# Spacer memsets between the GpSimd indirect gathers, with a rotating scratch tile and a semaphore for its reuse

A Trainium2 kernel in raw Bass, reviewed for correctness before it was run.

## The reference

~~~python
import numpy as np
import jax
import jax.numpy as jnp
def _softmax(x, axis=-1):
    return jax.nn.softmax(x, axis=axis)
def _gelu(x):
    return jax.nn.gelu(x, approximate=True)
def _silu(x):
    return jax.nn.silu(x)
def _sigmoid(x):
    return jax.nn.sigmoid(x)
def _layernorm(x, axis=-1, eps=1e-05):
    m = jnp.mean(x, axis=axis, keepdims=True)
    v = jnp.var(x, axis=axis, keepdims=True)
    return (x - m) / jnp.sqrt(v + eps)
def _scatter_add(tgt, idx, src, axis=0):
    return tgt.at[idx].add(src)
def _segment_sum(src, seg, n):
    return jax.ops.segment_sum(src, seg, n)
kernel_name = 'mk_gnn_preln_d1_gnn_r8_d8cb73'
def setup_inputs(seed: int=0):
    np.random.seed(seed)
    _w = jnp.asarray
    def _rec_inputs():
        import jax
        import jax.numpy as jnp
        _gk = jax.random.key(seed)
        x = -0.0001006 + 1 * jax.random.normal(jax.random.fold_in(_gk, 1), (12500, 48), jnp.float32)
        src = jax.random.randint(jax.random.fold_in(_gk, 2), (400000,), 0, 12500, jnp.int32)
        dst = jnp.minimum((12500 * jax.random.uniform(jax.random.fold_in(_gk, 3), (400000,)) ** 2.0).astype(jnp.int32), 99999)
        _o = jnp.argsort(dst, stable=True)
        src = src[_o]
        dst = dst[_o]
        edge_attr_32 = 0.000189758 + 1.00013 * jax.random.normal(jax.random.fold_in(_gk, 11), (400000, 32), jnp.float32)
        return (x, src, dst, edge_attr_32)
    x, src, dst, edge_attr_32 = _rec_inputs()
    def _L0_gnn_setup():
        import jax, jax.numpy as jnp
        import numpy as np
        N_NODES = 12500
        key = jax.random.key(seed)
        k1, k2, k3, k4, k5, k6 = jax.random.split(key, 6)
        node_dim, edge_dim, hidden = (48, 32, 128)
        E = 200000
        x = jax.random.normal(k1, (N_NODES, node_dim), dtype=jnp.float32)
        edge_index = jax.random.randint(k2, (2, E), 0, N_NODES, dtype=jnp.int64)
        edge_attr = jax.random.normal(k3, (E, edge_dim), dtype=jnp.float32)
        in_dim = 2 * node_dim + edge_dim
        s1 = 1.0 / np.sqrt(in_dim)
        s2 = 1.0 / np.sqrt(hidden)
        W1 = jax.random.uniform(k4, (in_dim, hidden), minval=-s1, maxval=s1, dtype=jnp.float32)
        b1 = jax.random.uniform(k5, (hidden,), minval=-s1, maxval=s1, dtype=jnp.float32)
        W2 = jax.random.uniform(k6, (hidden, node_dim), minval=-s2, maxval=s2, dtype=jnp.float32)
        b2 = jnp.zeros((node_dim,), dtype=jnp.float32)
        return {'x': x, 'edge_index': edge_index, 'edge_attr': edge_attr, 'W1': W1, 'b1': b1, 'W2': W2, 'b2': b2}
    _L0_gnn_all = _L0_gnn_setup()
    _L0_gnn_in = {k: v for k, v in _L0_gnn_all.items() if k in ('W1', 'b1', 'W2', 'b2')}
    del _L0_gnn_all
    return {'x': x, 'src': src, 'dst': dst, 'edge_attr_32': edge_attr_32, 'L0_gnn_W1': _L0_gnn_in['W1'], 'L0_gnn_b1': _L0_gnn_in['b1'], 'L0_gnn_W2': _L0_gnn_in['W2'], 'L0_gnn_b2': _L0_gnn_in['b2']}
def reference(x, src, dst, edge_attr_32, L0_gnn_W1, L0_gnn_b1, L0_gnn_W2, L0_gnn_b2):
    import jax
    import jax.numpy as jnp
    def _L0_gnn_ref(x, edge_index, edge_attr, W1, b1, W2, b2):
        import jax, jax.numpy as jnp
        import numpy as np
        N_NODES = 12500
        src, dst = (edge_index[0], edge_index[1])
        x_i = x[dst]
        x_j = x[src]
        tmp = jnp.concatenate([x_i, x_j, edge_attr], axis=1)
        h = jax.nn.relu(tmp @ W1 + b1)
        msg = h @ W2 + b2
        out = jax.ops.segment_sum(msg, dst, num_segments=N_NODES)
        return out
    edge_index = jnp.stack([src, dst])
    h = jnp.maximum(_layernorm(x, axis=-1), 0.0)
    x = x + _L0_gnn_ref(h, edge_index, edge_attr_32, L0_gnn_W1, L0_gnn_b1, L0_gnn_W2, L0_gnn_b2)
    return x
_drawn_inputs = setup_inputs
def setup_inputs(seed=0):
    import zlib
    import numpy as np
    out = dict(_drawn_inputs(seed))
    spreads = {'L0_gnn_b2': (0.0, 0.1)}
    factors = {}
    for name, (base, spread) in spreads.items():
        noise = np.random.default_rng([zlib.crc32(name.encode()), seed]).standard_normal(out[name].shape)
        drawn = base * np.exp(spread * noise) if base else spread * noise
        out[name] = jnp.asarray(drawn.astype(out[name].dtype))
    for name, factor in factors.items():
        out[name] = (out[name] * factor).astype(out[name].dtype)
    return out
~~~

## The kernel before

This version passed the check below.

Parts that the change does not touch are left out, as marked.

~~~python
from contextlib import ExitStack
import concourse.bass as bass
from concourse import mybir
F32 = mybir.dt.float32
I32 = mybir.dt.int32
F32R = mybir.dt.float32r
ALU = mybir.AluOpType
ACT = mybir.ActivationFunctionType
AX = mybir.AxisListType
ds = bass.ds
P = 128
BANK = 512
TILES = 4
SLOTS = 4
WIN = 48
EPS = 1e-5
PAD_NODE = 64
PERIOD = 16
BLOCKS = 9
RUN_PARTS = (6, 5)
RUN_BLOCKS = (5, 4)
PARTS = sum(RUN_PARTS)
LOW_BITS = 12
SPLIT_BITS = 6
WORD_SHIFT = 12
FIELD_SHIFT = 24
FIELD_MARK = 1 << FIELD_SHIFT + SPLIT_BITS - 1
HT_SLOTS = 4
EARLY = 16
EARLY_A = 32
EARLY_B = 8
EARLY_C = 24
FOLD = 4
LEAD = 4
STEP_TILES = (3, 3)
ROUND = len(STEP_TILES)
IDX_SLOTS = 2 * SLOTS
IDX_AHEAD = 3
ROUND_TILES = sum(STEP_TILES)
LEAD_TILES = LEAD // ROUND * ROUND_TILES
GATHER_TILES = PERIOD // ROUND * ROUND_TILES
CYCLE_TILES = GATHER_TILES + TILES
CYCLES = 58
EXTRA = 14
EXTRA_TILES = EXTRA // ROUND * ROUND_TILES
PAD_TILES = 5
COUNT_PIECES = PERIOD
ALL_TILES = EARLY * TILES + LEAD_TILES + CYCLES * CYCLE_TILES - TILES + EXTRA_TILES
def gnn(nc, x_rows, x_main, x_last, x_t, src_t, src_p, dst_t, dst_n, edge_t, w1, b1, w2, b2, out_t):
# ... lines 50 to 67 left out
    last = n_nodes - full * P
    node_tiles = full + 1
    padded = node_tiles * P
    chunk_tiles, units = 14, 7
    chunks = node_tiles // chunk_tiles
    e_row = 64
    k_rows = e_row + edge_feat
    h_rows = 2 * feat + 1
    late = 16
    late_groups = late + 2
    front = n_nodes * 95 // 100
    pieces = 5
    front_piece = front // pieces
    gen_cols, gen_k = 500, 5
    rounds = n_nodes // (gen_cols * gen_k)
    assert hidden == P and 0 < last < P and feat == WIN and k_rows <= P
    assert chunks * chunk_tiles == node_tiles and chunk_tiles == 2 * units
    assert n_tiles == ALL_TILES and cycles > EARLY + 5
    assert BLOCKS * PARTS >= node_tiles and RUN_PARTS[0] * words <= BANK and 2 * runs == PERIOD
    assert sum(RUN_BLOCKS) == BLOCKS
    assert PERIOD == 4 * SLOTS and LEAD == SLOTS and early_tiles == EARLY_A + EARLY_B + EARLY_C
    assert rounds * gen_cols * gen_k == n_nodes and front_piece * pieces == front
    a_table = nc.dram_tensor("a_table", [padded, hidden], F32).ap()
    b_table = nc.dram_tensor("b_table", [padded, hidden], F32).ap()
    dst_row = nc.dram_tensor("dst_row", [P, n_tiles], F32).ap()
    key_row = nc.dram_tensor("key_row", [P, p_cols], F32).ap()
    base_row = nc.dram_tensor("base_row", [1, groups], F32).ap()
    ctx = ExitStack()
    with ctx:
        def sb(name, shape, dt=F32):
            return ctx.enter_context(nc.sbuf_tensor(name, shape, dt))
        def sem(name):
            return ctx.enter_context(nc.semaphore(name))
        nodes = sb("nodes", [P, padded])
        src_sb = sb("src_sb", [P, n_tiles], I32)
        dst_sb = sb("dst_sb", [P, n_tiles], I32)
        dst_rel = sb("dst_rel", [P, n_tiles])
        gath = sb("gath", [P, SLOTS, TILES, hidden])
        lhs = sb("lhs", [k_rows, SLOTS, e_cols])
        rhs = sb("rhs", [k_rows, SLOTS, hidden])
        onehot = sb("onehot", [P, IDX_SLOTS, STEP_TILES[0], WIN])
        deg = sb("deg", [WIN, SLOTS])
        deg_diag = sb("deg_diag", [P, 2, FOLD * WIN])
        sums = sb("sums", [P, FOLD * WIN])
        sums_p = sb("sums_p", [P, WIN])
        idx = sb("idx", [P, IDX_SLOTS, STEP_TILES[0]], I32)
        work = sb("work", [P, node_tiles * feat])
        h_tab = sb("h_tab", [P, BLOCKS * PARTS, words], F32R)
        early_c = sb("early_c", [P, EARLY_C, feat])
        early_stat = sb("early_stat", [P, 5, early_tiles])
        p_hot_sb = sb("p_hot", [P, 2 * chunk_tiles * 2 * feat], F32R)
        early_now = sb("early_now", [P, TILES, feat])
        p_h = sb("p_h", [P, TILES, feat])
        rhs_p = sb("rhs_p", [P, hidden])
        p_b2_deg = sb("p_b2_deg", [P, feat])
        p_deg = sb("p_deg", [P, 1])
        key_sb = sb("key_sb", [P, 3, max(p_cols, chunk_tiles * whole // 2)])
        key_iota = sb("key_iota", [P, BLOCKS])
        part_from = sb("part_from", [P, PARTS + 1])
        sq_sb = sb("sq_sb", [P, 16, feat])
        stat = sb("stat", [P, 5, chunk_tiles])
        ident_r = sb("ident_r", [P, P], F32R)
        h_t = sb("h_t", [h_rows, HT_SLOTS, 2 * P], F32R)
        w_raw = sb("w_raw", [h_rows, 2, hidden])
        w_ab = sb("w_ab", [h_rows, 2, 2, hidden], F32R)
        w2_wide = sb("w2_wide", [hidden, P])
        b2_wide = sb("b2_wide", [P, P])
        ident = sb("ident", [P, P])
        ones_col = sb("ones_col", [P, 1])
        iota_gen = sb("iota_gen", [P, gen_cols])
        iota_part = sb("iota_part", [P, 1])
        base_f = sb("base_f", [1, groups])
        base_i = sb("base_i", [1, groups], I32)
        covered = sb("covered", [P, 1])
        counted = sb("counted", [P, COUNT_PIECES])
        flag = sb("flag", [1, 1], I32)
        late_min = sb("late_min", [1, 2])
        settled = sb("settled", [1, 1], I32)
        gen_idx = sb("gen_idx", [P, 2], I32)
        gen_dst = sb("gen_dst", [P, 2])
        gen_rel = sb("gen_rel", [P, gen_k])
        gen_off = sb("gen_off", [P, gen_k])
        gen_msg = sb("gen_msg", [P, feat])
        w2_sb, b2_bc = w2_wide[:, 0:feat], b2_wide[:, 0:feat]
        out_sb = nodes[0:feat, 0:n_nodes]
        half_stage = chunk_tiles * 2 * hidden
        ab_stage = nodes[:, 0:2 * half_stage].rearrange("p (b j t h) -> p b j t h", b=2, j=chunk_tiles, t=2)
        win_at = 2 * half_stage
        slot_cols = [STEP_TILES[u % ROUND] * P for u in range(SLOTS)]
        slot_at = [win_at + sum(slot_cols[0:u]) for u in range(SLOTS)]
        dst_bc = [nodes[e_row:e_row + WIN, slot_at[u]:slot_at[u] + slot_cols[u]] for u in range(SLOTS)]
        first_at = win_at + sum(slot_cols)
        first_node = nodes[e_row:e_row + WIN, first_at:first_at + groups]
        bc_at = first_at + groups
        base_bc = nodes[:, bc_at:bc_at + groups]
        early_at = bc_at + groups
        early_a = nodes[:, early_at:early_at + EARLY_A * feat].rearrange("p (t f) -> p t f", f=feat)
        gath_cols = gath[:].rearrange("p s t h -> p (s t h)")
        early_b = gath_cols[:, SLOTS * e_cols - EARLY_B * feat:SLOTS * e_cols].rearrange("p (t f) -> p t f", f=feat)
        assert EARLY_B * feat <= e_cols
        pack_low = (key_sb[:, 0:2, :].rearrange("p a c -> p (a c)")[:, 0:chunk_tiles * whole],
                    onehot[:].rearrange("p s t w -> p (s t w)")[:, 0:chunk_tiles * whole])
        spread_i = sq_sb[:].rearrange("p t f -> p (t f)")[:, 0:chunk_tiles * whole].rearrange(
            "p (j w) -> p j w", w=whole).bitcast(I32)
        h_pair = p_hot_sb[:].rearrange("p (b j f) -> p b j f", b=2, j=chunk_tiles)
        early_h = dst_sb[:, 0:early_tiles * feat].bitcast(F32).rearrange("p (t f) -> p t f", f=feat)
        early_parts = ((early_b, 0, EARLY_B), (early_a[:, 0:16, :], EARLY_B, 16), (early_a[:, 16:32, :], EARLY_B + 16, 16),
                       (early_c[:, 0:12, :], EARLY_B + EARLY_A, 12), (early_c[:, 12:24, :], EARLY_B + EARLY_A + 12, 12))
        held = EARLY_B + EARLY_A + 12
        p_dst_bc = nodes[e_row:e_row + WIN, 0:e_cols]
        dst_nat = dst_rel[:]
        gen_oh = h_tab[:].rearrange("p q f -> p (q f)")[:, 0:gen_k * gen_cols].rearrange("p (k c) -> p k c", k=gen_k)
        x_sb = work[:].rearrange("p (j f) -> p j f", f=feat)
        x_sb_i = x_sb.bitcast(I32)
        at = 0
        def part(cols):
            nonlocal at
            at += cols
            assert at <= node_tiles * feat
            return work[:, at - cols:at]
        p_hot = p_hot_sb[:, 0:2 * BLOCKS * P].rearrange("p (b i e) -> p b i e", b=2, i=BLOCKS)
        p_key = part(e_cols)
        assert e_cols <= chunk_tiles * feat
        p_sel = part(2 * PARTS * words).rearrange("p (b w j) -> p b w j", b=2, j=PARTS)
        p_words = part(TILES * words).rearrange("p (t w) -> p t w", t=TILES)
        p_words_i = p_words.bitcast(I32)
        p_low = part(TILES * whole).rearrange("p (t w) -> p t w", t=TILES).bitcast(I32)
        p_bits = part(TILES * whole).rearrange("p (t w) -> p t w", t=TILES).bitcast(I32)
        p_h_i = p_h[:].bitcast(I32)
        p_above = part((PARTS + 1) * TILES).rearrange("p (j t) -> p j t", t=TILES)
        p_mask = part(PARTS * TILES).rearrange("p (j t) -> p j t", t=TILES)
        p_lhs = part(e_cols)
        p_r = part(e_cols).rearrange("p (t h) -> p t h", t=TILES)
        p_onehot = part(TILES * WIN).rearrange("p (t w) -> p t w", t=TILES)
        inside = sq_sb[:].rearrange("p t f -> p (t f)").rearrange("p (b c) -> p b c", b=2)
        gen_z = gath[:, 0, 0, :]
        gen_b = gath[:, 1, 0, :]
        gen_a = gath[:, 2, 0, :]
        gen_zt = gath[:, 3, 0, :]
        ps = ctx.enter_context(nc.psum_tensor("ps", [P, 8, BANK], F32))
        ps_ab = ps[:, 0:4, :].rearrange("p s (j w) -> p s j w", j=2)
        ps_ht = ps[0:2 * feat, 4:6, 0:2 * P]
        ps_z = ps[:, 0:2, :]
        ps_sum = ps[:, 2, 0:FOLD * WIN]
        ps_out = ps[:, 3, 0:FOLD * WIN]
        ps_end = ps[:, 5, 0:FOLD * WIN]
        ps_sum_p = ps[:, 2, FOLD * WIN:(FOLD + 1) * WIN]
        ps_out_p = ps[0:feat, 3, FOLD * WIN:(FOLD + 1) * WIN]
        ps_cov = ps[0:1, 4, 0:1]
        ps_run = ps[:, 4:6, 0:RUN_PARTS[0] * words]
        ps_p = ps[:, 6, :]
        iota_ps = ps[:, 7, 0:WIN]
        key_iota_ps = ps[:, 7, WIN:WIN + BLOCKS]
        stores = ((0, 3), (3, 7))
        store_of = [k for k, (u0, u1) in enumerate(stores) for _ in range(u0, u1)]
        x_first, x_second, x_rest = sem("x_first"), sem("x_second"), sem("x_rest")
        x_tail, xt_in, pads_zero = sem("x_tail"), sem("xt_in"), sem("pads_zero")
        w_in, we_in, w2_in = sem("w_in"), sem("we_in"), sem("w2_in")
        dst_in, dst_nat_in, src_in = sem("dst_in"), sem("dst_nat_in"), sem("src_in")
        dst_float, dst_row_stored = sem("dst_float"), sem("dst_row_stored")
        tail_zero, ident_zero, ident_ready = sem("tail_zero"), sem("ident_zero"), sem("ident_ready")
        ones_ready, iota_ready, iota_copied = sem("ones_ready"), sem("iota_ready"), sem("iota_copied")
        base_step, base_ready, base_stored, base_spread = sem("base_step"), sem("base_ready"), sem("base_stored"), sem("base_spread")
        rel_ready, wide_ready = sem("rel_ready"), sem("wide_ready")
        first_ready, inside_step = sem("first_ready"), sem("inside_step")
        cov_summed, flag_ready = sem("cov_summed"), sem("flag_ready")
        settled_step, settled_ready = sem("settled_step"), sem("settled_ready")
        stat_step, var_ready, std_ready, rstd_ready = sem("stat_step"), sem("var_ready"), sem("std_ready"), sem("rstd_ready")
        h_ready, h_turned, ht_ready = sem("h_ready"), sem("h_turned"), sem("ht_ready")
        prod_ready, ab_ready = sem("prod_ready"), sem("ab_ready")
        b_stored = [[sem(f"b_stored{k}_{b}") for b in range(2)] for k in range(len(stores))]
        a_stored = [[sem(f"a_stored{k}_{b}") for b in range(2)] for k in range(len(stores))]
        idx_ready, hot_ready, hott_ready = sem("idx_ready"), sem("hot_ready"), sem("hott_ready")
        gathered = [sem(f"gathered{u}") for u in range(SLOTS)]
        loaded = [sem(f"loaded{u}") for u in range(SLOTS)]
        dst_loaded = [sem(f"dst_loaded{u}") for u in range(SLOTS)]
        z_lead, z_added, r_ready = sem("z_lead"), sem("z_added"), sem("r_ready")
        summed, sums_copied, b2_ready = sem("summed"), sem("sums_copied"), sem("b2_ready")
        end_folded, out_added = sem("end_folded"), sem("out_added")
        out_stored = sem("out_stored")
        g_idx_in, g_e_in, g_gathered = sem("g_idx_in"), sem("g_e_in"), sem("g_gathered")
        g_z, g_step, g_r, g_turned, g_rt = sem("g_z"), sem("g_step"), sem("g_r"), sem("g_turned"), sem("g_rt")
        g_prod, g_msg, g_hot, g_sum, g_acc = sem("g_prod"), sem("g_msg"), sem("g_hot"), sem("g_sum"), sem("g_acc")
        key_step, key_stored = sem("key_step"), sem("key_stored")
        hi_ready, lo_ready, wide_zero, w_hi_ready, w_lo_ready = sem("hi_ready"), sem("lo_ready"), sem("wide_zero"), sem("w_hi_ready"), sem("w_lo_ready")
        p_key_in, p_loaded, p_dst_in = sem("p_key_in"), sem("p_loaded"), sem("p_dst_in")
        p_hot_ready, p_above_ready, p_mask_ready = sem("p_hot_ready"), sem("p_above_ready"), sem("p_mask_ready")
        p_picked, p_h_ready, p_lhs_ready = sem("p_picked"), sem("p_h_ready"), sem("p_lhs_ready")
        p_dst_hot, p_dst_hot_t, p_r_ready = sem("p_dst_hot"), sem("p_dst_hot_t"), sem("p_r_ready")
        p_b2_ready, p_copied = sem("p_b2_ready"), sem("p_copied")
        p_out_added = sem("p_out_added")
        early_in, early_step, early_var = sem("early_in"), sem("early_step"), sem("early_var")
        early_rows = [sem(f"early_rows{q}") for q in range(5)]
        early_std, early_rstd, early_ready = sem("early_std"), sem("early_rstd"), sem("early_ready")
        early_kept = sem("early_kept")
        pack_step, packed, words_kept = sem("pack_step"), sem("packed"), sem("words_kept")
        ident_copied = sem("ident_copied")
        unpack_step, p_unpacked = sem("unpack_step"), sem("p_unpacked")
        waited = sem("waited")
        a_rows = a_table.rearrange("(j p) h -> p j h", p=P)
        b_rows = b_table.rearrange("(j p) h -> p j h", p=P)
        dst_flat = dst_row.rearrange("p t -> (p t)").unsqueeze(0)
        key_flat = key_row.rearrange("p t -> (p t)").unsqueeze(0)
        def group_of(k, it):
            if k < LEAD:
                return EARLY + k
            k -= LEAD
            c = min(k // PERIOD, cycles - 1)
            return EARLY + LEAD + c * (PERIOD + 1) + k - c * PERIOD + it * (PERIOD + 1)
        def step_tiles(k):
            return STEP_TILES[k % ROUND]
        def within(k):
            return k // ROUND * ROUND_TILES + sum(STEP_TILES[0:k % ROUND])
        def tile_of(k, it):
            if k < LEAD:
                return early_tiles + within(k)
            k -= LEAD
            c = min(k // PERIOD, cycles - 1)
            return early_tiles + LEAD_TILES + c * CYCLE_TILES + within(k - c * PERIOD) + it * CYCLE_TILES
        def p_tile(c, it):
            return early_tiles + LEAD_TILES + GATHER_TILES + (c + it) * CYCLE_TILES
        kinds = 2 + 3 * ROUND
        def by_kind(rows):
            a, b = early_tiles, early_tiles + LEAD_TILES
            c = b + (cycles - 1) * CYCLE_TILES
            early = rows[:, 0:a].rearrange("p (g t) -> p g t", t=TILES)
            lead = rows[:, a:b].rearrange("p (j t) -> p j t", t=ROUND_TILES)
            whole = rows[:, b:c].rearrange("p (c t) -> p c t", t=CYCLE_TILES)
            steps = whole[:, :, 0:GATHER_TILES].rearrange("p c (j t) -> p c j t", t=ROUND_TILES)
            last = rows[:, c:c + GATHER_TILES + EXTRA_TILES].rearrange("p (j t) -> p j t", t=ROUND_TILES)
            ends = [(sum(STEP_TILES[0:h]), sum(STEP_TILES[0:h + 1])) for h in range(ROUND)]
            return ([early, whole[:, :, GATHER_TILES:]] + [lead[:, :, t0:t1] for t0, t1 in ends]
                    + [steps[:, :, :, t0:t1] for t0, t1 in ends] + [last[:, :, t0:t1] for t0, t1 in ends])
        def bases_by_kind(row):
            a, b = EARLY, EARLY + LEAD
            c = b + (cycles - 1) * (PERIOD + 1)
            lead = row[:, a:b].rearrange("p (j h) -> p j h", h=ROUND)
            whole = row[:, b:c].rearrange("p (c g) -> p c g", g=PERIOD + 1)
            steps = whole[:, :, 0:PERIOD].rearrange("p c (j h) -> p c j h", h=ROUND)
            last = row[:, c:groups].rearrange("p (j h) -> p j h", h=ROUND)
            return ([row[:, 0:a], whole[:, :, PERIOD]] + [lead[:, :, h] for h in range(ROUND)]
                    + [steps[:, :, :, h] for h in range(ROUND)] + [last[:, :, h] for h in range(ROUND)])
        def fills(k, it):
            return k // SLOTS + 1 + PERIOD // SLOTS * it
        def p_group(c, it):
            return EARLY + LEAD + PERIOD + (c + it) * (PERIOD + 1)
        def place_p(c, it):
            return 2 * c + 1 + 2 * it if c < EARLY else c + EARLY + it
        def place_e(c, it):
            return 2 * c + 2 * it
        def step_summed(c, j, it):
            return (c + it) * PERIOD + j + LEAD - 2
        def z_summed(k, it):
            return it * PERIOD + k - 1
        def fold_summed(k, it):
            return it * PERIOD + k // FOLD * FOLD + FOLD + 1
        block = ctx.enter_context(nc.Block())
        @block.sync
        def _(sp):
            sp.dma_start(x_sb[:, 0:chunk_tiles, :], x_main[:, 0:chunk_tiles, :]).then_inc(x_first, 16)
            sp.dma_start(x_sb[:, chunk_tiles:2 * chunk_tiles, :], x_main[:, chunk_tiles:2 * chunk_tiles, :]
                         ).then_inc(x_second, 16)
            sp.dma_start(x_sb[:, 2 * chunk_tiles:full, :], x_main[:, 2 * chunk_tiles:full, :]).then_inc(x_rest, 16)
            sp.wait_ge(pads_zero, 1)
            for r in (0, feat):
                sp.dma_start(w_raw[r:r + feat, 0, :], w1[0:feat, :]).then_inc(w_in, 16)
                sp.dma_start(w_raw[r:r + feat, 1, :], w1[feat:2 * feat, :]).then_inc(w_in, 16)
            sp.dma_start(w_raw[2 * feat:h_rows, 0, :], b1).then_inc(w_in, 16)
            sp.wait_ge(tail_zero, 1)
            sp.dma_start(x_sb[0:last, full, :], x_last).then_inc(x_tail, 16)
            sp.dma_start(dst_sb[:], dst_t).then_inc(dst_in, 16)
            sp.dma_start(dst_nat.bitcast(I32), dst_n).then_inc(dst_nat_in, 16)
            sp.dma_start(src_sb[:, early_tiles:n_tiles], src_t[:, early_tiles:n_tiles]).then_inc(src_in, 16)
# ... lines 341 to 432 left out
            for k in range(SLOTS):
                load_a(k, 0)
            for b in (1, 0):
                for k in range(len(stores)):
                    sp.wait_ge(b_stored[k][b], 16 * ((chunks + 1 - b) // 2))
                sp.dma_start(out_sb[:, b * half_stage:(b + 1) * half_stage], x_t[:, b * half_stage:(b + 1) * half_stage]
                             ).then_inc(xt_in, 16)
            sp.wait_ge(words_kept, chunks)
            cycle(0, 0, first=True)
            cycle(1, 0)
            with sp.Fori(0, EARLY - 2) as it:
                cycle(2, it)
            cycle(EARLY, 0)
            cycle(EARLY + 1, 0)
            with sp.Fori(0, cycles - 4 - EARLY) as it:
                cycle(EARLY + 2, it)
            cycle(cycles - 2, 0, more=False)
            cycle(cycles - 1, 0, final=True, more=False)
            sp.wait_ge(flag_ready, 1)
            outside = sp.value_load(flag[0:1, 0:1], min_val=0, max_val=n_edges)
            with sp.If(outside > 0):
                sp.wait_ge(out_added, fetched)
                sp.wait_ge(p_out_added, items + EARLY)
                def load_tile(t):
                    sp.dma_start(gen_idx[:, 0:1], src_t[:, ds(t, 1)], allow_slow_non_contiguous=True).then_inc(g_idx_in, 16)
                    sp.dma_start(gen_idx[:, 1:2], dst_t[:, ds(t, 1)], allow_slow_non_contiguous=True).then_inc(g_idx_in, 16)
                    sp.dma_start(lhs[e_row:k_rows, 1, 0:P], edge_t[:, ds(t * P, P)]).then_inc(g_e_in, 16)
                load_tile(0)
                with sp.Fori(1, true_tiles) as t:
                    sp.wait_ge(g_acc, t * rounds)
                    sp.sem_inc(waited)
                    load_tile(t)
                sp.wait_ge(g_acc, true_tiles * rounds)
            with sp.Else():
                sp.wait_ge(out_added, fetched)
                sp.wait_ge(p_out_added, items + EARLY)
            sp.dma_start(out_t[:, front:n_nodes], out_sb[:, front:n_nodes]).then_inc(out_stored, 16)
            front_settled = sp.value_load(settled[0:1, 0:1], min_val=0, max_val=1)
            with sp.If(front_settled < 1):
                for k in range(pieces):
                    part = slice(k * front_piece, (k + 1) * front_piece)
                    sp.dma_start(out_t[:, part], out_sb[:, part]).then_inc(out_stored, 16)
            with sp.Else():
                sp.nop()
            sp.wait_ge(out_stored, 16 * (pieces + 1))
        @block.gpsimd
        def _(pool):
            nc.gpsimd.memset(x_sb[:, full, :], 0.0).then_inc(tail_zero, 1)
            nc.gpsimd.memset(ident[:], 0.0).then_inc(ident_zero, 1)
            pool.wait_ge(ident_zero, 1)
            nc.gpsimd.affine_select(out=ident[:], in_=ident[:], compare_op=ALU.not_equal, fill=1.0, base=0,
                                    pattern=[[-1, P]], channel_multiplier=1).then_inc(ident_ready, 1)
            nc.gpsimd.memset(ones_col[:], 1.0).then_inc(ones_ready, 1)
            nc.gpsimd.iota(iota_gen[:, 0:WIN], [[1, WIN]], base=0, channel_multiplier=0,
                           allow_small_or_imprecise_dtypes=True).then_inc(iota_ready, 1)
            nc.gpsimd.iota(iota_part[:], [[0, 1]], base=0, channel_multiplier=1,
                           allow_small_or_imprecise_dtypes=True).then_inc(iota_ready, 1)
            nc.gpsimd.iota(key_iota[:], [[P, BLOCKS]], base=0, channel_multiplier=1,
                           allow_small_or_imprecise_dtypes=True).then_inc(iota_ready, 1)
            nc.gpsimd.iota(part_from[:], [[span, PARTS + 1]], base=0, channel_multiplier=0,
                           allow_small_or_imprecise_dtypes=True).then_inc(iota_ready, 1)
            pool.wait_ge(early_in, 16)
            for q, (rows, first, count) in enumerate(early_parts):
                for t in range(count):
                    pool.indirect_dma_start(rows[:, t, :], None, x_rows, bass.IndirectOffsetOnAxis(
                        ap=src_sb[:, first + t:first + t + 1], axis=0)).then_inc(early_rows[q], 16)
            for k in range(len(stores)):
                pool.wait_ge(b_stored[k][0], 16 * ((chunks + 1) // 2))
                pool.wait_ge(b_stored[k][1], 16 * (chunks // 2))
            def gather_group(k, it):
                s, u, v = it * PERIOD + k, k % SLOTS, k % IDX_SLOTS
                pool.wait_ge(idx_ready, s + 1)
                if k >= SLOTS:
                    pool.wait_ge(summed, s - SLOTS + 1)
                pool.sem_inc(waited)
                for t in range(step_tiles(k)):
                    pool.indirect_dma_start(
                        gath[:, u, t, :], None, b_table,
                        bass.IndirectOffsetOnAxis(ap=idx[:, v, t:t + 1], axis=0)).then_inc(gathered[u], 16)
            for k in range(LEAD):
                if k == SLOTS - 1:
                    pool.wait_ge(early_ready, 1)
                gather_group(k, 0)
            with pool.Fori(0, cycles) as it:
                for k in range(LEAD, LEAD + PERIOD):
                    gather_group(k, it)
            for k in range(fetched - EXTRA, fetched):
                gather_group(k, 0)
            nc.gpsimd.iota(iota_gen[:, WIN:gen_cols], [[1, gen_cols - WIN]], base=WIN, channel_multiplier=0,
                           allow_small_or_imprecise_dtypes=True).then_inc(iota_ready, 1)
            nc.gpsimd.iota(gen_off[:], [[gen_cols, gen_k]], base=0, channel_multiplier=0,
                           allow_small_or_imprecise_dtypes=True).then_inc(iota_ready, 1)
            pool.wait_ge(flag_ready, 1)
            outside = pool.value_load(flag[0:1, 0:1], min_val=0, max_val=n_edges)
            with pool.If(outside > 0):
                pool.wait_ge(summed, fetched)
                with pool.Fori(0, true_tiles) as t:
                    pool.wait_ge(g_idx_in, 32 * (t + 1))
                    pool.sem_inc(waited)
                    pool.indirect_dma_start(gen_b, None, b_table, bass.IndirectOffsetOnAxis(
                        ap=gen_idx[:, 0:1], axis=0)).then_inc(g_gathered, 16)
                    pool.indirect_dma_start(gen_a, None, a_table, bass.IndirectOffsetOnAxis(
                        ap=gen_idx[:, 1:2], axis=0)).then_inc(g_gathered, 16)
            with pool.Else():
                pool.nop()
        @block.scalar
        def _(act):
            def root(c):
                act.wait_ge(var_ready, c + 1)
                nc.scalar.activation(stat[:, 3, :], stat[:, 2, :], ACT.Sqrt).then_inc(std_ready, 1)
            def keep_hi(c):
                act.wait_ge(h_ready, c + 1)
                if c >= 2:
                    act.wait_ge(h_turned, (c - 1) * units)
                nc.scalar.copy(h_pair[:, c % 2, :, 0:feat], x_sb[:, c * chunk_tiles:(c + 1) * chunk_tiles, :]).then_inc(hi_ready, 1)
            def keep_words(c):
                part = slice(c * chunk_tiles, (c + 1) * chunk_tiles)
                act.wait_ge(packed, c + 1)
                nc.scalar.copy(h_tab[:, part, 0:feat], x_sb[:, part, :])
                nc.scalar.copy(h_tab[:, part, feat:words], pack_low[c % 2].rearrange("p (j w) -> p j w", w=whole)
                               ).then_inc(words_kept, 1)
            def take_ht(n):
                act.wait_ge(h_turned, n + 1)
                if n >= HT_SLOTS:
                    act.wait_ge(prod_ready, n - HT_SLOTS + 1)
                nc.scalar.copy(h_t[0:2 * feat, n % HT_SLOTS, :], ps_ht[:, n % 2, :]).then_inc(ht_ready, 1)
            def take_ab(c, u):
                act.wait_ge(prod_ready, c * units + u + 1)
                if c >= 2:
                    act.wait_ge(b_stored[store_of[u]][c % 2], 16 * (c // 2))
                    act.wait_ge(a_stored[store_of[u]][c % 2], 16 * (c // 2))
                nc.scalar.copy(ab_stage[:, c % 2, 2 * u:2 * u + 2, :, :].rearrange("p j t h -> p j (t h)"),
                               ps_ab[:, (c * units + u) % 4, :, :]).then_inc(ab_ready, 1)
            act.dma_start(src_sb[:, 0:early_tiles], src_t[:, 0:early_tiles]).then_inc(early_in, 16)
            act.wait_ge(ident_ready, 1)
            nc.scalar.copy(ident_r[:], ident[:]).then_inc(ident_copied, 1)
            root(0)
            act.wait_ge(w_in, 80)
            nc.scalar.copy(w_ab[:, 0, :, :], w_raw[:]).then_inc(w_hi_ready, 1)
            keep_hi(0)
            take_ht(0)
            for c in range(chunks):
                for u in range(units):
                    if u == 1 and c + 1 < chunks:
                        root(c + 1)
                    if u == 3 and c + 1 < chunks:
                        keep_hi(c + 1)
                    if c * units + u + 1 < chunks * units:
                        take_ht(c * units + u + 1)
                    take_ab(c, u)
                    if u == units - 2 and c >= 4:
# ... lines 584 to 600 left out
            def take_idx(k, it):
                s, u, n = it * PERIOD + k, k % IDX_SLOTS, step_tiles(k)
                if k >= IDX_SLOTS:
                    act.wait_ge(summed, s - IDX_SLOTS + 1)
                nc.scalar.copy(idx[:, u, 0:n], src_sb[:, ds(tile_of(k, it), n)]).then_inc(idx_ready, 1)
            def weigh_b2(k, it):
                s, u = it * PERIOD + k, k % SLOTS
                act.wait_ge(hott_ready, s + 1)
                if k >= 2 * FOLD:
                    act.wait_ge(summed, fold_summed(k - 2 * FOLD, it))
                act.sem_inc(waited)
                c0 = k % FOLD * WIN
                nc.scalar.activation(deg_diag[0:WIN, k // FOLD % 2, c0:c0 + WIN], ident[0:WIN, 0:WIN], ACT.Copy,
# ... lines 614 to 625 left out
            def pick(r, c, it):
# ... lines 627 to 629 left out
                if q == 0 and (t >= 2 or c):
                    act.wait_ge(p_h_ready, n * TILES + t - 1)
                act.sem_inc(waited)
                for j in range(RUN_PARTS[q]):
                    at_j = RUN_PARTS[0] * q + j
# ... lines 635 to 721 left out
        def _(dve):
# ... lines 723 to 900 left out
            def make_hot(k, it):
                s, u, n = it * PERIOD + k, k % IDX_SLOTS, step_tiles(k)
                if k >= IDX_SLOTS:
                    dve.wait_ge(summed, s - IDX_SLOTS + 1)
                nc.vector.tensor_tensor(
                    onehot[:, u, 0:n, :], iota_ps.unsqueeze(1).to_broadcast([P, n, WIN]),
# ... lines 907 to 1109 left out
            with dve.If(outside > 0):
                dve.wait_ge(iota_ready, 6)
                with dve.Fori(0, true_tiles) as t:
# ... lines 1113 to 1133 left out
                    dve.wait_ge(g_step, 6 * t + 6)
                    dve.sem_inc(waited)
                    with dve.Fori(0, rounds) as r:
                        k = t * rounds + r
# ... lines 1138 to 1150 left out
        def _(pe):
# ... lines 1152 to 1194 left out
            def make_sums(k, it):
                s, u = it * PERIOD + k, k % SLOTS
                pe.wait_ge(r_ready, s + 1)
                for t in range(step_tiles(k)):
                    mm = nc.tensor.matmul(ps_sum[:, k % FOLD * WIN:(k % FOLD + 1) * WIN], gath[:, u, t, :], onehot[:, k % IDX_SLOTS, t, :],
                                          start=(t == 0), stop=(t == step_tiles(k) - 1))
                mm.then_inc(summed, 1)
# ... lines 1202 to 1219 left out
            def turn_p(c, it):
                pe.wait_ge(p_unpacked, 2 * (c + it + 1))
                pe.sem_inc(waited)
                for t in range(TILES):
                    nc.tensor.transpose(ps_p[0:feat, t * P:(t + 1) * P], p_h[:, t, :], ident[:])
            def turn_e(c, it):
                pe.wait_ge(early_kept, c + it + 1)
                pe.sem_inc(waited)
                for t in range(TILES):
                    nc.tensor.transpose(ps_p[0:feat, t * P:(t + 1) * P], early_now[:, t, :], ident[:])
# ... lines 1230 to 1304 left out
            with pe.If(outside > 0):
                pe.wait_ge(out_added, fetched)
                pe.wait_ge(p_out_added, items + EARLY)
                with pe.Fori(0, true_tiles) as t:
                    pe.wait_ge(g_e_in, 16 * (t + 1))
                    pe.sem_inc(waited)
                    nc.tensor.matmul(ps[:, 0, 0:hidden], lhs[e_row:k_rows, 1, 0:P], rhs[e_row:k_rows, 0, :],
                                     start=True, stop=True).then_inc(g_z, 1)
# ... lines 1313 to 1316 left out
                    pe.wait_ge(g_msg, t + 1)
                    pe.sem_inc(waited)
                    with pe.Fori(0, rounds) as r:
                        pe.wait_ge(g_hot, t * rounds + r + 1)
# ... lines 1321 to 1326 left out
_INS = ["x_rows", "x_main", "x_last", "x_t", "src_t", "src_p", "dst_t", "dst_n", "edge_t", "w1", "b1", "w2", "b2"]
# ... lines 1328 to 1342 left out
def kernel(x, src, dst, edge_attr_32, L0_gnn_W1, L0_gnn_b1, L0_gnn_W2, L0_gnn_b2):
# ... lines 1344 to 1349 left out
    for name, a in zip(_INS, given):
        arrays[f"in_{name}"] = a
        args.append(nc.dram_tensor(f"in_{name}", a.shape, mybir.dt.from_np(a.dtype), kind="ExternalInput").ap())
    out = nc.dram_tensor("out_t", given[3].shape, F32, kind="ExternalOutput").ap()
# ... lines 1354 to 1357 left out
~~~

## The change

The change puts a tiny GpSimd `memset` in front of every indirect gather of `b_table` rows in `gather_group`, so that the gathers of a group are spaced out on the Pool queue instead of being issued back to back. The memsets write a scratch tile `spacer` with one column per index slot and tile, and nothing reads it. Each memset increments `spaced`. Before a column of the rotation is written again, the Pool queue waits on `spaced` for the memsets issued `IDX_SLOTS` groups earlier.

~~~diff
--- before.py
+++ after.py
@@ -138,8 +138,9 @@
         iota_part = sb("iota_part", [P, 1])
         base_f = sb("base_f", [1, groups])
         base_i = sb("base_i", [1, groups], I32)
         covered = sb("covered", [P, 1])
+        spacer = sb("spacer", [P, IDX_SLOTS, STEP_TILES[0]])
         counted = sb("counted", [P, COUNT_PIECES])
         flag = sb("flag", [1, 1], I32)
         late_min = sb("late_min", [1, 2])
         settled = sb("settled", [1, 1], I32)
@@ -262,9 +263,9 @@
         early_kept = sem("early_kept")
         pack_step, packed, words_kept = sem("pack_step"), sem("packed"), sem("words_kept")
         ident_copied = sem("ident_copied")
         unpack_step, p_unpacked = sem("unpack_step"), sem("p_unpacked")
-        waited = sem("waited")
+        waited, spaced = sem("waited"), sem("spaced")
         a_rows = a_table.rearrange("(j p) h -> p j h", p=P)
         b_rows = b_table.rearrange("(j p) h -> p j h", p=P)
         dst_flat = dst_row.rearrange("p t -> (p t)").unsqueeze(0)
         key_flat = key_row.rearrange("p t -> (p t)").unsqueeze(0)
@@ -503,10 +504,13 @@
                 s, u, v = it * PERIOD + k, k % SLOTS, k % IDX_SLOTS
                 pool.wait_ge(idx_ready, s + 1)
                 if k >= SLOTS:
                     pool.wait_ge(summed, s - SLOTS + 1)
+                if k >= IDX_SLOTS:
+                    pool.wait_ge(spaced, STEP_TILES[0] * (s - IDX_SLOTS + 1))
                 pool.sem_inc(waited)
                 for t in range(step_tiles(k)):
+                    nc.gpsimd.memset(spacer[:, v, t:t + 1], 0.0).then_inc(spaced, 1)
                     pool.indirect_dma_start(
                         gath[:, u, t, :], None, b_table,
                         bass.IndirectOffsetOnAxis(ap=idx[:, v, t:t + 1], axis=0)).then_inc(gathered[u], 16)
             for k in range(LEAD):
~~~

## The check

The check is the build for the chip, then a run in the instruction-level simulator with its race detector on. The run must end, and the outputs must be finite and agree with the reference within bounds. The ways it can end:

A. it passes
B. a data race: two accesses to the same memory (SBUF, PSUM or DRAM) that nothing orders, a PSUM bank conflict among them
C. a semaphore race: a wait that different increments can meet, or an increment or clear that is not ordered with a wait and can change what the wait sees
D. deadlock or hang: instructions wait on each other for ever, whether the build finds the cycle, the simulator stops, or the run times out
E. NaN or inf turns up in an output or on the way
F. wrong values: finite, but they differ from the reference by more than the check allows
G. a read of memory that was never written or still holds another tile's data, or an access out of bounds
H. the build refuses the kernel: no space, an operand or instruction that the hardware rules do not allow, or a check of the builder such as low-precision accumulation
I. the chip stops the program with an error

## The review, before the run

The arithmetic does not change. `spacer` has no reader, and the gathers keep their operands and their `idx_ready` and `summed` waits. The risk lies in ordering, semaphore counts and space.

**Counts on `spaced`.** Both entries of `STEP_TILES` are 3, so every group adds exactly 3. Before group s, 3·s increments have been issued. The wait asks for `STEP_TILES[0] * (s - IDX_SLOTS + 1)` = 3(s−7), which is the memsets of groups 0 to s−8. The wait can always be met, so Pool cannot block on itself. At s = 8 it asks for 3 of 24. At s = 945 it asks for 2814 of 2835. Only Pool memsets increment `spaced`, in one queue, so no foreign increment can satisfy the wait.

**Slot rotation.** `v = k % IDX_SLOTS` equals s mod 8, because `PERIOD` = 16 is a multiple of 8. Group s therefore writes the same three `spacer` columns as group s−8. Where the wait is emitted, it asks for exactly the right writer.

**Where the wait is emitted.** This place deserves the least trust. The guard is `if k >= IDX_SLOTS`, tested on the Python k and not on s. The loop is `for k in range(LEAD, LEAD + PERIOD)` inside `pool.Fori(0, cycles)`, so k runs 4 to 19 on every trip. For k = 4..7 the wait is never emitted, which is right only when `it` = 0.

The neighbouring guard `if k >= SLOTS` is sound because `LEAD == SLOTS` makes it true for the whole loop. The new threshold of 8 is not.

At it = 1, k = 4, s = 20 and the memset writes `spacer[:, 4, :]`. The earlier writer is s = 12. The newest `spaced` wait ran at it = 0, k = 19 and asked for 3·12 = 36, which covers groups 0 to 11 only. Groups 20 to 23 thus overwrite the columns of groups 12 to 15 with no wait on those memsets. The pattern repeats on every later trip.

**Other paths that might order it.** At s = 20 Pool also waits for `summed` ≥ 17. That proves the gathers of s = 16 landed, and they were issued after the memsets of s = 12. Issue is not completion, however: a DMA's semaphore reports its own data, not an earlier memset by the issuing engine. `idx_ready` comes from ScalarE and adds nothing about the memsets.

What remains is same-engine program order. On silicon each Q7 core would serve its own 16 partitions in order and both writes are zero, so the values are harmless. The checker may be stricter. This kernel already waits on `ident_zero` between two Pool instructions, and it keeps `*_step` semaphores whose names suggest same-engine ordering elsewhere. The new wait has no purpose other than ordering one Pool write after another. If that ordering is required, four groups per trip lack it. If write-after-write on one in-order engine is accepted, the gap is invisible.

**Existing buffers.** `idx[:, v, t]` is still read after `idx_ready`. `gath[:, u, t, :]` is still reused only after `summed`. An added instruction in front of each gather delays it and removes no dependency.

**Space.** `spacer` takes 8·3·4 = 96 bytes per partition. A sum over the visible tiles, with an estimate for `words`, comes to about 205 KiB against roughly 208 KiB usable, so it should fit. The named semaphores come to about 128 of the 256 on the core, of which some are reserved.

**Operand legality.** `spacer[:, v, t:t+1]` is a [128, 1] fp32 SBUF slice, and a Pool memset there is legal. No PSUM is touched.

**Numerics, NaN and uninitialised reads.** Nothing reads `spacer`, so none of these can arise from it.

Chances: A 0.32, B 0.58, C 0.03, D 0.01, E 0.005, F 0.01, G 0.01, H 0.03, I 0.005.

Forecast: B

## The result

The version failed with a data race.

~~~text
RaceCondition: Single-core race (core 0)
WRITE(spacer) without proper synchronization with prior op WRITE(spacer) which is Pool instruction #150, but this WRITE is only synchronized with Pool instructions through #148.
Prior Instruction I-3951 :  PL Memset out=[dt.float32@spacer_set+12:[[24, 128], [1, 1]]] mode=Const constant=0  update:S[spaced]++1
Current Instruction I-3794 :  PL Memset out=[dt.float32@spacer_set+12:[[24, 128], [1, 1]]] mode=Const constant=0  update:S[spaced]++1
~~~

## The repair

A later version passed the same check. Against the failing version:

~~~diff
--- before.py
+++ after.py
@@ -499,20 +499,19 @@
                         ap=src_sb[:, first + t:first + t + 1], axis=0)).then_inc(early_rows[q], 16)
             for k in range(len(stores)):
                 pool.wait_ge(b_stored[k][0], 16 * ((chunks + 1) // 2))
                 pool.wait_ge(b_stored[k][1], 16 * (chunks // 2))
             def gather_group(k, it):
                 s, u, v = it * PERIOD + k, k % SLOTS, k % IDX_SLOTS
                 pool.wait_ge(idx_ready, s + 1)
                 if k >= SLOTS:
                     pool.wait_ge(summed, s - SLOTS + 1)
-                if k >= IDX_SLOTS:
-                    pool.wait_ge(spaced, STEP_TILES[0] * (s - IDX_SLOTS + 1))
+                    pool.wait_ge(spaced, STEP_TILES[0] * (it * PERIOD + max(k - IDX_SLOTS + 1, 1)))
                 pool.sem_inc(waited)
                 for t in range(step_tiles(k)):
                     nc.gpsimd.memset(spacer[:, v, t:t + 1], 0.0).then_inc(spaced, 1)
                     pool.indirect_dma_start(
                         gath[:, u, t, :], None, b_table,
                         bass.IndirectOffsetOnAxis(ap=idx[:, v, t:t + 1], axis=0)).then_inc(gathered[u], 16)
             for k in range(LEAD):
                 if k == SLOTS - 1:
                     pool.wait_ge(early_ready, 1)
~~~

## Why

**The fault.** `gather_group` rotates the columns of `spacer` by `v = k % IDX_SLOTS`. `PERIOD` is 16 and `IDX_SLOTS` is 8, so group s writes the same three columns as group s−8. The reuse wait stands behind `if k >= IDX_SLOTS`, and k is the Python index of the unrolled body, not the global group s.

Inside `pool.Fori(0, cycles)`, k runs over `range(LEAD, LEAD + PERIOD)`, that is 4 to 19 on every trip. For k = 4 to 7 no wait on `spaced` is built. On trip 0 those groups write fresh columns. On every later trip they reuse columns that the previous trip wrote at k = 12 to 15.

**The arithmetic.** Each group adds 3 to `spaced`. On trip 1, k = 4 is group 20 and its slot is 4. The earlier writer is group 12, which is k = 12 of trip 0.

The last `spaced` wait before group 20 is at group 19 and asks for 3·(19−7) = 36. That covers groups 0 to 11 and stops one group short of group 12. The first memset of group 20 is therefore the first unordered write.

**The message.** Both instructions write `spacer_set+12` with a row step of 24. Counted in elements like that step, 12 is slot 4, tile 0, as predicted. The two instruction names differ, so they are different copies of the body, and slot 4 has k = 4 and k = 12 in the loop. The reverse pair, group 4 then group 12, is excluded because group 12 waits for 15, which covers groups 0 to 4.

The gap from #148 to #150 also fits. The last memset of group 11, its gather, and the first memset of group 12 are three consecutive Pool operations if waits and `sem_inc(waited)` are left out, as they are in the count below. A count of the Pool operations in the code (8 at the start, 64 early gathers, 72 in groups 0 to 11) makes the first memset of group 12 the 145th, near 150 but not equal. How the tool numbers instructions is not shown.

Group 20 also waits for `summed` ≥ 17. That wait follows from gathers issued after the memsets of group 12. The tool still counts synchronisation only through #148, so neither those gathers nor Pool's program order counted as completion of the memset.

**The repair.** The `spaced` wait moves under `if k >= SLOTS`. Since `LEAD == SLOTS`, every group of the loop body and of the tail now has one. The threshold becomes `STEP_TILES[0] * (it * PERIOD + max(k - IDX_SLOTS + 1, 1))`.

For k ≥ 8 the value is the old 3·(s−7). For k = 4 to 7 it is 3·(16·it + 1), which covers groups 0 to 16·it. The writers to be covered are at most group 16·it − 1, so the ordering holds. Group 20 now waits for 51, and the memsets of group 12 are within the first 39.

The `max(..., 1)` keeps the value positive on trip 0, where the plain expression gives 3·(4−7) = −9 at k = 4. It asks for somewhat more than needed on later trips. It cannot block, because group 16·it + 4 is preceded by 3·(16·it + 4) issued increments.

This supplies the missing order and does not hide the access from the checker. Removing the old guard and adding the new threshold are the whole repair. The memset, its `then_inc(spaced, 1)` and the gathers are unchanged.

**Not settled.** The run stopped at one report, so the same gap at k = 5 to 7 and on later trips is read from the code, not run.

## On a chip

Harm to the result is unlikely: both writes store 0.0 and the change adds no reader of `spacer`, so either order leaves the same bytes. The Trainium skill's GPSIMD Engine Reference also says that each Q7 core serves its own 16 partitions and goes on to the next instruction after its share, and here both memsets cover the same partitions. This rests on the code and that page; no chip run is shown.

## The review in hindsight

The review named the fault and chose the right letter. The deciding step was to test the guard against the loop range instead of against s: "The newest `spaced` wait ran at it = 0, k = 19 and asked for 3·12 = 36, which covers groups 0 to 11 only." The slot and the pair of groups it predicted agree with the offset in the message.

It also closed the side path through `summed` correctly by separating issue from completion, and the message bears this out by counting only through #148.

The remaining doubt was whether same-engine order would be accepted. The support from `ident_zero` was limited: the `affine_select` there reads `ident` as well as writing it, so that wait does not show that a pure write after write needs one. The stronger hint was the one also given, that the new wait had no purpose other than ordering Pool writes against Pool writes.

## What to carry to other kernels

When a body is unrolled inside a runtime loop, a Python guard on the local index decides once for all trips. Check that every first-trip exemption still holds on trip 1, by computing the last wait in force before each unguarded reuse. When a guard is modelled on a neighbouring one, check whether its threshold covers the whole range of the body, as `k >= SLOTS` did here and `k >= IDX_SLOTS` did not, and if not, which other wait orders the iterations left out. In raw code the race detector asked for a semaphore even between two writes of one engine, and a later DMA's completion did not stand in for it.
